# Third rounding buffer for the first row of adjacency tiles, overlaid on the weight slots, with the residue splits redistributed between the Vector engine and GpSimd

A Trainium2 kernel in raw Bass, reviewed for correctness before it was run.

## The reference

~~~python
import numpy as np
import jax
import jax.numpy as jnp
def _softmax(x, axis=-1):
    return jax.nn.softmax(x, axis=axis)
def _gelu(x):
    return jax.nn.gelu(x, approximate=True)
def _silu(x):
    return jax.nn.silu(x)
def _sigmoid(x):
    return jax.nn.sigmoid(x)
def _layernorm(x, axis=-1, eps=1e-05):
    m = jnp.mean(x, axis=axis, keepdims=True)
    v = jnp.var(x, axis=axis, keepdims=True)
    return (x - m) / jnp.sqrt(v + eps)
def _scatter_add(tgt, idx, src, axis=0):
    return tgt.at[idx].add(src)
def _segment_sum(src, seg, n):
    return jax.ops.segment_sum(src, seg, n)
kernel_name = 'mk_adj_resnorm_d2_adj_r2_c0c3eb'
def setup_inputs(seed: int=0):
    np.random.seed(seed)
    _w = jnp.asarray
    def _rec_inputs():
        import jax
        import jax.numpy as jnp
        _gk = jax.random.key(seed)
        x = -8.776e-05 + 1 * jax.random.normal(jax.random.fold_in(_gk, 1), (4096, 128), jnp.float32)
        _a = jax.random.bernoulli(jax.random.fold_in(_gk, 2), 0.000976562, (4096, 4096))
        _a = jnp.logical_or(_a, jnp.eye(4096, dtype=bool))
        _af = _a.astype(jnp.float32)
        _af = _af * jax.random.uniform(jax.random.fold_in(_gk, 3), (4096, 4096), jnp.float32, 0.05, 1)
        adj = _af
        return (x, adj)
    x, adj = _rec_inputs()
    def _L0_gnn_setup():
        import jax, jax.numpy as jnp
        import numpy as np
        N = 10000
        D = 128
        F = 128
        K = F // 8
        key = jax.random.key(seed)
        k1, k2, k3, k4, k5 = jax.random.split(key, 5)
        h = jax.random.normal(k1, (N, D), dtype=jnp.float32)
        adj = jax.random.uniform(k2, (N, N), dtype=jnp.float32)
        W1 = jax.random.normal(k3, (D, K), dtype=jnp.float32) * 0.05
        W2 = jax.random.normal(k4, (K, D, F), dtype=jnp.float32) * 0.05
        b = jax.random.normal(k5, (K, F), dtype=jnp.float32) * 0.05
        return {'h': h, 'adj': adj, 'W1': W1, 'W2': W2, 'b': b}
    _L0_gnn_all = _L0_gnn_setup()
    _L0_gnn_in = {k: v for k, v in _L0_gnn_all.items() if k in ('W1', 'W2', 'b')}
    del _L0_gnn_all
    def _L1_gnn_setup():
        import jax, jax.numpy as jnp
        import numpy as np
        N = 4096
        D = 128
        CUTOFF = 1.0
        MU = 1.0
        SIGMA = 0.5
        def sensitivity(r, mu, sigma):
            return jnp.exp(-(1.0 / r - 1.0 / mu) ** 2 / (2.0 * sigma * sigma))
        key = jax.random.key(seed)
        k_z, k_d, k_w = jax.random.split(key, 3)
        z = jax.random.normal(k_z, (N, D), dtype=jnp.float32)
        dist_matrix = jax.random.uniform(k_d, (N, N), dtype=jnp.float32) * 2.0 + 0.05
        W = jax.random.normal(k_w, (D, D), dtype=jnp.float32)
        B = jnp.zeros((D,), dtype=jnp.float32)
        return {'z': z, 'dist_matrix': dist_matrix, 'W': W, 'B': B}
    _L1_gnn_all = _L1_gnn_setup()
    _L1_gnn_in = {k: v for k, v in _L1_gnn_all.items() if k in ('W', 'B')}
    del _L1_gnn_all
    return {'x': x, 'adj': adj, 'L0_gnn_W1': _L0_gnn_in['W1'], 'L0_gnn_W2': _L0_gnn_in['W2'], 'L0_gnn_b': _L0_gnn_in['b'], 'L1_gnn_W': _L1_gnn_in['W'], 'L1_gnn_B': _L1_gnn_in['B']}
def reference(x, adj, L0_gnn_W1, L0_gnn_W2, L0_gnn_b, L1_gnn_W, L1_gnn_B):
    import jax
    import jax.numpy as jnp
    def _L0_gnn_ref(h, adj, W1, W2, b):
        import jax, jax.numpy as jnp
        import numpy as np
        N = 10000
        D = 128
        F = 128
        K = F // 8
        node = h @ W1
        hw = jnp.einsum('nc,kcf->nkf', h, W2)
        x = jnp.einsum('nk,nkf->nf', node, hw)
        x = adj @ x
        x = x + node @ b
        return jax.nn.relu(x)
    def _L1_gnn_ref(z, dist_matrix, W, B):
        import jax, jax.numpy as jnp
        import numpy as np
        N = 4096
        D = 128
        CUTOFF = 1.0
        MU = 1.0
        SIGMA = 0.5
        def sensitivity(r, mu, sigma):
            return jnp.exp(-(1.0 / r - 1.0 / mu) ** 2 / (2.0 * sigma * sigma))
        msg = z @ W + B
        sens = sensitivity(dist_matrix, MU, SIGMA)
        weights = jnp.where(dist_matrix < CUTOFF, sens, 0.0)
        return weights @ msg
    x = _layernorm(x + _L0_gnn_ref(x, adj, L0_gnn_W1, L0_gnn_W2, L0_gnn_b), axis=-1)
    x = _layernorm(x + _L1_gnn_ref(x, adj, L1_gnn_W, L1_gnn_B), axis=-1)
    return x
_drawn_inputs = setup_inputs
def setup_inputs(seed=0):
    import zlib
    import numpy as np
    out = dict(_drawn_inputs(seed))
    spreads = {'L1_gnn_B': (0.0, 0.592)}
    factors = {}
    for name, (base, spread) in spreads.items():
        noise = np.random.default_rng([zlib.crc32(name.encode()), seed]).standard_normal(out[name].shape)
        drawn = base * np.exp(spread * noise) if base else spread * noise
        out[name] = jnp.asarray(drawn.astype(out[name].dtype))
    for name, factor in factors.items():
        out[name] = (out[name] * factor).astype(out[name].dtype)
    return out
~~~

## The kernel before

This version passed the check below.

~~~python
from contextlib import ExitStack
import concourse.bass as bass
from concourse import mybir
F32 = mybir.dt.float32
F32R = mybir.dt.float32r
ALU = mybir.AluOpType
ACT = mybir.ActivationFunctionType
P = 128
CH = 4
BW = CH * P
EPS = 1e-5
TINY = 2.0 ** -60
SCALE_STEP = 0
ACT_ROUNDS = (0, 2, 4, 6)
VECTOR_SPLITS = (0, 1, 2, 3, 4, 5, 6, 7)
RING = 4
LAG = 3
LEAD = 1
SPLIT_LEAD = 3
ROW_LEAD = 5
COL_LEAD = 3
L1_BANKS = 4
EARLY = 5
HW_BANKS = (4, 2)
TAIL_LAG = 2
MEAN_LAG = 1
SQUARE_LAG = 2
SCALE_LAG = 3
def at_least(engine, semaphore, count):
    if not isinstance(count, int) or count > 0:
        engine.wait_ge(semaphore, count)
def block_of(tensor, index):
    return tensor[:, bass.ds(index * BW, BW)]
def gnn_kernel(nc, adjT, xT, W1, W1T, W2, b0, W, B, outT):
    NB = adjT.shape[0]
    K = W1.shape[1]
    D = xT.shape[0]
    N = NB * BW
    KG = CH
    QUARTERS = K // KG
    HALF = CH // 2
    GROUPS = HALF * QUARTERS
    STEPS = HALF * (K + 1)
    FOLDS = HALF * (K.bit_length() - 1)
    assert GROUPS % HW_BANKS[0] == 0 and GROUPS % HW_BANKS[1] == 0 and D == P and xT.shape[1] == N and NB % RING == 0 and NB % 2 == 0
    with ExitStack() as ctx:
        def sb(name, shape, dt=F32, stack=ctx):
            return stack.enter_context(nc.sbuf_tensor(name, shape, dt))
        def psum(name, shape, stack=ctx):
            return stack.enter_context(nc.psum_tensor(name, shape, F32))
        def sem(name):
            return ctx.enter_context(nc.semaphore(name))
        x0_hi = sb("x0_hi", [P, NB * CH, P], F32R)
        x0_lo = sb("x0_lo", [P, NB * CH, P], F32R)
        sumT = sb("sumT", [P, N])
        row_in = sb("row_in", [P, RING, CH, BW])
        col_in = sb("col_in", [P, RING, CH, BW])
        wts = sb("wts", [P, RING, CH, BW])
        x_row = sb("x_row", [P, BW])
        W_sb = sb("W_sb", [P, P])
        W1_sb = sb("W1_sb", [P, K])
        W1T_sb = sb("W1T_sb", [K, P])
        b0_sb = sb("b0_sb", [K, P])
        W1b = sb("W1b", [P, P])
        B_sb = sb("B_sb", [P, CH, P])
        mean_w = sb("mean_w", [P, P])
        node = sb("node", [P, 2, CH, K])
        with ExitStack() as first:
            W2_hi = sb("W2_hi", [P, K, P], F32R, first)
            W2_lo = sb("W2_lo", [P, K, P], F32R, first)
            x_in = sb("x_in", [P, 2, BW], F32, first)
            x_hi = sb("x_hi", [P, 2, BW], F32R, first)
            x_lo = sb("x_lo", [P, 2, BW], F32R, first)
            x0_acc = sb("x0_acc", [P, 2, CH, P], F32, first)
            part_acc = sb("part_acc", [P, HALF, 2, P], F32, first)
            prods = sb("prods", [P, HALF, K, P], F32, first)
        adj_hi = sb("adj_hi", [P, 2, CH, BW], F32R)
        adj_lo = sb("adj_lo", [P, 2, CH, BW], F32R)
        y = sb("y", [P, BW])
        yc = sb("yc", [P, BW])
        sq = sb("sq", [P, BW])
        rstd = sb("rstd", [P, BW])
        x1T = sb("x1T", [P, BW])
        msg = sb("msg", [P, CH, P])
        W2_in = wts[:, 0, :, :].rearrange("p c (k f) -> p (c k) f", f=P)
        sq_f = [row_in[:, s, 0, :] for s in range(2)]
        rstd_f = [row_in[:, s, 1, :] for s in range(2)]
        acc_ps = psum("acc_ps", [P, BW])
        mean_ps = psum("mean_ps", [P, BW])
        node_ps = [acc_ps[:, 0:CH * K], mean_ps[:, 0:CH * K]]
        w1b_ps = mean_ps[:, CH * K:CH * K + P]
        with ExitStack() as first:
            hw_ps = [psum(f"hw_ps_{half}", [P, banks, KG, P], first) for half, banks in enumerate(HW_BANKS)]
        l1_ps = psum("l1_ps", [P, L1_BANKS, BW])
        var_ps = psum("var_ps", [P, BW])
        msg_ps = psum("msg_ps", [P, CH, P])
        mean_f = [mean_ps[:, :], msg_ps[:, :, :].rearrange("p c f -> p (c f)")]
        var_f = [var_ps[:, :], acc_ps[:, :]]
        const_in = sem("const_in")
        w1_in = sem("w1_in")
        w2_in = sem("w2_in")
        x_in_sem = [sem(f"x_in_{s}") for s in range(2)]
        x_row_in = sem("x_row_in")
        row_tile_in = [sem(f"row_tile_in_{s}") for s in range(RING)]
        col_tile_in = [sem(f"col_tile_in_{s}") for s in range(RING)]
        mean_w_filled = sem("mean_w_filled")
        sum_cleared = sem("sum_cleared")
        w1b_made = sem("w1b_made")
        w1b_copied = sem("w1b_copied")
        w2_hi_made = sem("w2_hi_made")
        w2_lo_made = sem("w2_lo_made")
        x_hi_made = sem("x_hi_made")
        x_lo_made = sem("x_lo_made")
        node_made = sem("node_made")
        node_copied = sem("node_copied")
        hw_made = [sem(f"hw_made_{h}") for h in range(2)]
        prods_made = sem("prods_made")
        fold_step = sem("fold_step")
        sum_step = sem("sum_step")
        x0_hi_made = sem("x0_hi_made")
        x0_lo_made = sem("x0_lo_made")
        adj_hi_made = [sem(f"adj_hi_made_{s}") for s in range(2)]
        adj_lo_made = [sem(f"adj_lo_made_{s}") for s in range(2)]
        row_tile_done = sem("row_tile_done")
        acc_done = sem("acc_done")
        y_made = sem("y_made")
        mean_made = sem("mean_made")
        yc_made = sem("yc_made")
        sq_made = sem("sq_made")
        var_made = sem("var_made")
        ln_var_made = sem("ln_var_made")
        rstd_made = sem("rstd_made")
        x1_made = sem("x1_made")
        x1_added = sem("x1_added")
        msg_made = sem("msg_made")
        msg_copied = sem("msg_copied")
        ln_made = sem("ln_made")
        inv_made = sem("inv_made")
        square_made = sem("square_made")
        exp_made = sem("exp_made")
        wts_made = sem("wts_made")
        col_tile_done = sem("col_tile_done")
        sum_added = sem("sum_added")
        out_made = sem("out_made")
        out_stored = sem("out_stored")
        CONSTS = 4 * 16
        def row_tile_count(r, g):
            return 16 * (NB // RING * r + g // RING + 1)
        def numbered(c, u):
            return NB * c + u, u % RING, u % NB, c + u // NB
        def exists(r, g):
            return not isinstance(r, int) or 0 <= NB * r + g < NB * NB
        def is_early(c, u):
            return isinstance(c, int) and NB * c + u < RING
        def tail_tiles(g):
            if g == LAG - 2:
                return list(range(g - LAG, g - TAIL_LAG + 1))
            return [g - (LAG if g < LAG - 2 else TAIL_LAG)]
        def dve_steps(n):
            return KG * (n + 1) + (n + 1) // QUARTERS
        def lo_count(r, g):
            return NB // 2 * r + g // 2 + 1
        block = ctx.enter_context(nc.Block())
        @block.sync
        def _(sp):
            def load_row_tile(r, g):
                at_least(sp, adj_lo_made[g % 2], lo_count(r, g - RING))
                sp.dma_start(row_in[:, g % RING, :, :], adjT[r + g // NB, g % NB]).then_inc(row_tile_in[g % RING], 16)
            def load_col_tile(c, u):
                t, slot, j, col = numbered(c, u)
                at_least(sp, wts_made, t - RING + 1)
                sp.dma_start(col_in[:, slot, :, :], adjT[j, col]).then_inc(col_tile_in[slot], 16)
            def load_x_row(r):
                at_least(sp, y_made, r)
                sp.dma_start(x_row[:, :], block_of(xT, r)).then_inc(x_row_in, 16)
            def load_x(pair, s):
                g = pair * 2 + s
                at_least(sp, x_lo_made, g - 1)
                at_least(sp, node_made, g - 1)
                sp.dma_start(x_in[:, s, :], block_of(xT, g)).then_inc(x_in_sem[s], 16)
            sp.dma_start(W2_in, W2.rearrange("k c f -> c k f")).then_inc(w2_in, 16)
            load_x(0, 0)
            sp.dma_start(W1_sb[:, :], W1).then_inc(w1_in, 16)
            load_x(0, 1)
            sp.dma_start(W1T_sb[:, :], W1T).then_inc(const_in, 16)
            sp.dma_start(b0_sb[:, :], b0).then_inc(const_in, 16)
            sp.dma_start(W_sb[:, :], W).then_inc(const_in, 16)
            sp.dma_start(B_sb[:, :, :], B).then_inc(const_in, 16)
            load_x_row(0)
            for s in range(2):
                load_x(1, s)
            for g in range(RING):
                load_row_tile(0, g)
                load_col_tile(0, g)
            with sp.Fori(2, NB // 2) as pair:
                for s in range(2):
                    load_x(pair, s)
            for g in range(RING, ROW_LEAD):
                load_row_tile(0, g)
            def loads(r):
                if not isinstance(r, int) or 0 < r < NB:
                    load_x_row(r)
                for g in range(NB):
                    if exists(r, g + ROW_LEAD):
                        load_row_tile(r, g + ROW_LEAD)
                    if exists(r - 1, g + COL_LEAD) and not is_early(r - 1, g + COL_LEAD):
                        load_col_tile(r - 1, g + COL_LEAD)
            for r in (0, 1):
                loads(r)
            with sp.Fori(2, NB - 1) as r:
                loads(r)
            for r in (NB - 1, NB):
                loads(r)
            for j in range(NB):
                sp.wait_ge(out_made, j + 1)
                sp.dma_start(block_of(outT, j), block_of(sumT, j)).then_inc(out_stored, 16)
            sp.wait_ge(out_stored, 16 * NB)
        @block.tensor
        def _(pe):
            def node_product(pair, s):
                g = pair * 2 + s
                pe.wait_ge(x_in_sem[s], 16 * (pair + 1))
                at_least(pe, node_copied, g - 1)
                for c in range(CH):
                    mm = pe.matmul(node_ps[s][:, c * K:(c + 1) * K], x_in[:, s, c * P:(c + 1) * P], W1_sb[:, :],
                                   start=True, stop=True)
                mm.then_inc(node_made, 1)
            def hidden(pair, s):
                g = pair * 2 + s
                pe.wait_ge(x_lo_made, g + 1)
                for n in range(GROUPS):
                    for half in range(2):
                        c = HALF * half + n // QUARTERS
                        q = n % QUARTERS
                        banks = HW_BANKS[half]
                        if half == 0:
                            at_least(pe, sum_step, (g - int(n < banks)) * STEPS + dve_steps((n - banks) % GROUPS))
                        else:
                            at_least(pe, prods_made, g * GROUPS + n + 1 - banks)
                        out = hw_ps[half][:, n % banks, :, :]
                        nodes = slice(c * P, (c + 1) * P)
                        ks = slice(q * KG, (q + 1) * KG)
                        pe.matmul(out, x_hi[:, s, nodes], W2_hi[:, ks, :], start=True, stop=False)
                        pe.matmul(out, x_hi[:, s, nodes], W2_lo[:, ks, :], start=False, stop=False)
                        pe.matmul(out, x_lo[:, s, nodes], W2_hi[:, ks, :], start=False,
                                  stop=True).then_inc(hw_made[half], 1)
            def first_stage(pair, s):
                if not isinstance(pair, int) or pair * 2 + s + 1 < NB:
                    node_product(pair + s, 1 - s)
                hidden(pair, s)
            def row_tile(r, g):
                if g == 0:
                    at_least(pe, y_made, r)
                if isinstance(r, int) and r == 0:
                    pe.wait_ge(x0_lo_made, g + 1)
                pe.wait_ge(adj_lo_made[g % 2], lo_count(r, g))
                for c in range(CH):
                    k, s = g * CH + c, g % 2
                    pe.matmul(acc_ps[:, :], x0_hi[:, k, :], adj_hi[:, s, c, :], start=(g == 0 and c == 0), stop=False)
                    pe.matmul(acc_ps[:, :], x0_lo[:, k, :], adj_hi[:, s, c, :], start=False, stop=False)
                    mm = pe.matmul(acc_ps[:, :], x0_hi[:, k, :], adj_lo[:, s, c, :], start=False, stop=False)
                mm.then_inc(row_tile_done, 1)
            def node_bias(r):
                pe.wait_ge(x_row_in, 16 * (r + 1))
                pe.matmul(acc_ps[:, :], W1b[:, :], x_row[:, :], start=False, stop=True).then_inc(acc_done, 1)
            def mean(r):
                pe.wait_ge(y_made, r + 1)
                pe.matmul(mean_ps[:, :], mean_w[:, :], y[:, :], start=True, stop=True).then_inc(mean_made, 1)
            def variance(r):
                pe.wait_ge(sq_made, r + 1)
                pe.matmul(var_ps[:, :], mean_w[:, :], sq[:, :], start=True, stop=True).then_inc(var_made, 1)
            def messages(r):
                pe.wait_ge(x1_made, r + 1)
                for c in range(CH):
                    mm = pe.matmul(msg_ps[:, c, :], x1T[:, c * P:(c + 1) * P], W_sb[:, :], start=True, stop=True)
                mm.then_inc(msg_made, 1)
            def col_tile(c, u):
                t, slot, j, col = numbered(c, u)
                if j == 0:
                    pe.wait_ge(msg_copied, col + 1)
                at_least(pe, sum_added, t - L1_BANKS + 1)
                pe.wait_ge(wts_made, t + 1)
                for k in range(CH):
                    mm = pe.matmul(l1_ps[:, j % L1_BANKS, :], msg[:, k, :], wts[:, slot, k, :],
                                   start=(k == 0), stop=(k == CH - 1))
                mm.then_inc(col_tile_done, 1)
            def row(r):
                before = not isinstance(r, int) or r > 0
                for g in range(NB):
                    if before and g == LAG - 1:
                        messages(r - 1)
                    row_tile(r, g)
                    if g == NB - 1:
                        node_bias(r)
                    if exists(r - 1, g - LAG):
                        col_tile(r - 1, g - LAG)
                    if before and g == 0:
                        variance(r - 1)
                    if g == NB - 1:
                        mean(r)
            def tail(g):
                if g == LAG - 1:
                    messages(NB - 1)
                for u in tail_tiles(g):
                    if u < NB:
                        col_tile(NB - 1, u)
                if g == 0:
                    variance(NB - 1)
                i = g - TAIL_LAG - MEAN_LAG
                if 0 <= i < NB:
                    pe.wait_ge(sum_added, NB * (NB - 1) + i + 1)
                    pe.matmul(mean_f[i % 2], mean_w[:, :], block_of(sumT, i),
                              start=True, stop=True).then_inc(mean_made, 1)
                i = g - TAIL_LAG - SCALE_LAG
                if 0 <= i < NB:
                    pe.wait_ge(sq_made, NB + i + 1)
                    pe.matmul(var_f[i % 2], mean_w[:, :], sq_f[i % 2],
                              start=True, stop=True).then_inc(var_made, 1)
            pe.wait_ge(w1_in, 16)
            node_product(0, 0)
            pe.wait_ge(const_in, CONSTS)
            pe.matmul(w1b_ps, W1T_sb[:, :], b0_sb[:, :], start=True, stop=True).then_inc(w1b_made, 1)
            pe.wait_ge(w2_lo_made, 1)
            pe.wait_ge(w1b_copied, 1)
            for s in range(2):
                first_stage(0, s)
            with pe.Fori(1, NB // 2 - 1) as pair:
                for s in range(2):
                    first_stage(pair, s)
            for s in range(2):
                first_stage(NB // 2 - 1, s)
            pe.wait_ge(mean_w_filled, 1)
            for r in (0, 1):
                row(r)
            with pe.Fori(2, NB - 1) as r:
                row(r)
            row(NB - 1)
            for g in range(NB + TAIL_LAG + SCALE_LAG):
                tail(g)
        @block.scalar
        def _(act):
            def copy_node(g, s):
                act.wait_ge(node_made, g + 1)
                at_least(act, sum_step, (g - 1) * STEPS)
                at_least(act, prods_made, (g - 1) * GROUPS)
                act.activation(node[:, s, :, :], node_ps[s].rearrange("p (c k) -> p c k", k=K),
                               ACT.Copy).then_inc(node_copied, 1)
            def first_stage(pair, s):
                g = pair * 2 + s
                if not isinstance(pair, int) or g + 1 < NB:
                    copy_node(g + 1, 1 - s)
                act.wait_ge(node_copied, g + 1)
                for n in range(GROUPS):
                    c2, q = n // QUARTERS, n % QUARTERS
                    act.wait_ge(hw_made[1], g * GROUPS + n + 1)
                    if q == 0:
                        at_least(act, fold_step, (g - 1) * FOLDS + (c2 + 1) * FOLDS // HALF)
                    for kk in range(KG):
                        k = q * KG + kk
                        op = act.activation(prods[:, c2, k, :], hw_ps[1][:, n % HW_BANKS[1], kk, :], ACT.Copy,
                                            scale=node[:, s, HALF + c2, k:k + 1])
                    op.then_inc(prods_made, 1)
            def take_ln(c, u):
                t, slot, _, _ = numbered(c, u)
                act.wait_ge(col_tile_in[slot], 16 * (NB // RING * c + u // RING + 1))
                at_least(act, col_tile_done, t - RING + 1)
                act.activation(wts[:, slot, :, :], col_in[:, slot, :, :], ACT.Ln, bias=TINY).then_inc(ln_made, 1)
            def take_inverse(c, u):
                t, slot, _, _ = numbered(c, u)
                act.wait_ge(ln_made, t + 1)
                act.activation(wts[:, slot, :, :], wts[:, slot, :, :], ACT.Exp, scale=-1.0).then_inc(inv_made, 1)
            def take_exp(c, u):
                t, slot, _, _ = numbered(c, u)
                act.wait_ge(square_made, t + 1)
                act.activation(wts[:, slot, :, :], wts[:, slot, :, :], ACT.Exp, bias=-2.0,
                               scale=-2.0).then_inc(exp_made, 1)
            def round_adj(r, g):
                act.wait_ge(row_tile_in[g % RING], row_tile_count(r, g))
                at_least(act, row_tile_done, NB * r + g - 1)
                act.activation(adj_hi[:, g % 2, :, :], row_in[:, g % RING, :, :],
                               ACT.Copy).then_inc(adj_hi_made[g % 2], 1)
            def square(n, into, centred):
                act.wait_ge(yc_made, n + 1)
                act.activation(into, centred, ACT.Square).then_inc(sq_made, 1)
            def inverse_root(n, into, variance):
                act.wait_ge(var_made, n + 1)
                act.activation(into, variance, ACT.Ln, bias=EPS).then_inc(ln_var_made, 1)
                act.wait_ge(ln_var_made, n + 1)
                act.activation(into, into, ACT.Exp, scale=-0.5).then_inc(rstd_made, 1)
            act.preload_act_table_set("natural_log_exp_and_others")
            copy_node(0, 0)
            for s in range(2):
                first_stage(0, s)
            with act.Fori(1, NB // 2 - 1) as pair:
                for s in range(2):
                    first_stage(pair, s)
            for s in range(2):
                first_stage(NB // 2 - 1, s)
            for half in range(2):
                act.wait_ge(hw_made[half], NB * GROUPS)
            for g in range(SPLIT_LEAD):
                if g in ACT_ROUNDS:
                    round_adj(0, g)
            def row(r):
                before = not isinstance(r, int) or r > 0
                for g in range(NB):
                    c, u = (r - 1, g + LEAD) if before else (0, g + LEAD - EARLY)
                    starts = exists(c, u) and not (before and is_early(c, u))
                    if starts:
                        take_ln(c, u)
                    if before and g == 0:
                        inverse_root(r - 1, rstd[:, :], var_ps[:, :])
                    if starts:
                        take_inverse(c, u)
                    if g == NB - 1:
                        square(r, sq[:, :], yc[:, :])
                    if exists(c, u - 1) and not (before and is_early(c, u)):
                        take_exp(c, u - 1)
                    if exists(r, g + SPLIT_LEAD) and (g + SPLIT_LEAD) % NB in ACT_ROUNDS:
                        round_adj(r, g + SPLIT_LEAD)
            def tail(g):
                u = g + LEAD
                if u < NB:
                    take_ln(NB - 1, u)
                if g == 0:
                    inverse_root(NB - 1, rstd[:, :], var_ps[:, :])
                if u < NB:
                    take_inverse(NB - 1, u)
                if u - 1 < NB:
                    take_exp(NB - 1, u - 1)
                i = g - TAIL_LAG - SCALE_LAG
                if 0 <= i < NB:
                    inverse_root(NB + i, rstd_f[i % 2], var_f[i % 2])
            for r in (0, 1):
                row(r)
            with act.Fori(2, NB - 1) as r:
                row(r)
            row(NB - 1)
            for g in range(NB + TAIL_LAG + SCALE_LAG):
                tail(g)
        @block.vector
        def _(dve):
            def round_x(pair, s):
                g = pair * 2 + s
                dve.wait_ge(x_in_sem[s], 16 * (pair + 1))
                for half in range(2):
                    at_least(dve, hw_made[half], (g - 1) * GROUPS)
                dve.tensor_copy(x_hi[:, s, :], x_in[:, s, :]).then_inc(x_hi_made, 1)
                dve.wait_ge(x_hi_made, g + 1)
                dve.tensor_tensor(x_lo[:, s, :], x_in[:, s, :], x_hi[:, s, :], ALU.subtract).then_inc(x_lo_made, 1)
            def sum_over_k(g, s):
                dve.wait_ge(node_copied, g + 1)
                at_least(dve, x0_lo_made, g - 1)
                for n in range(GROUPS):
                    c, q = n // QUARTERS, n % QUARTERS
                    dve.wait_ge(hw_made[0], g * GROUPS + n + 1)
                    for kk in range(KG):
                        k = q * KG + kk
                        acc = part_acc[:, c, k % 2, :]
                        hw = hw_ps[0][:, n % HW_BANKS[0], kk, :]
                        scale = node[:, s, c, k:k + 1]
                        step = g * STEPS + c * (K + 1) + k
                        if k < 2:
                            dve.tensor_scalar(acc, hw, scale, None, ALU.mult).then_inc(sum_step, 1)
                        else:
                            dve.wait_ge(sum_step, step - 1)
                            dve.scalar_tensor_tensor(out=acc, in0=hw, scalar=scale, in1=acc, op0=ALU.mult,
                                                     op1=ALU.add).then_inc(sum_step, 1)
                    if q == QUARTERS - 1:
                        dve.wait_ge(sum_step, g * STEPS + c * (K + 1) + K)
                        dve.tensor_tensor(x0_acc[:, s, c, :], part_acc[:, c, 0, :], part_acc[:, c, 1, :],
                                          ALU.add).then_inc(sum_step, 1)
            def round_x0(g, s):
                dve.wait_ge(sum_step, (g + 1) * STEPS)
                dve.wait_ge(fold_step, (g + 1) * FOLDS)
                dve.tensor_copy(x0_hi[:, bass.ds(g * CH, CH), :], x0_acc[:, s, :, :]).then_inc(x0_hi_made, 1)
                dve.wait_ge(x0_hi_made, g + 1)
                dve.tensor_tensor(x0_lo[:, bass.ds(g * CH, CH), :], x0_acc[:, s, :, :],
                                  x0_hi[:, bass.ds(g * CH, CH), :], ALU.subtract).then_inc(x0_lo_made, 1)
            def first_stage(pair, s):
                g = pair * 2 + s
                if not isinstance(pair, int) or g + 1 < NB:
                    round_x(pair + s, 1 - s)
                sum_over_k(g, s)
                if not isinstance(pair, int) or g > 0:
                    round_x0(g - 1, 1 - s)
            def mask(c, u):
                t, slot, _, _ = numbered(c, u)
                dve.wait_ge(exp_made, t + 1)
                dve.scalar_tensor_tensor(out=wts[:, slot, :, :].rearrange("p c n -> p (c n)"),
                                         in0=col_in[:, slot, :, :].rearrange("p c n -> p (c n)"), scalar=1.0,
                                         in1=wts[:, slot, :, :].rearrange("p c n -> p (c n)"), op0=ALU.is_lt,
                                         op1=ALU.mult).then_inc(wts_made, 1)
            def take_square(c, u):
                t, slot, _, _ = numbered(c, u)
                dve.wait_ge(inv_made, t + 1)
                w = wts[:, slot, :, :].rearrange("p c n -> p (c n)")
                dve.scalar_tensor_tensor(out=w, in0=w, scalar=2.0, in1=w, op0=ALU.subtract,
                                         op1=ALU.mult).then_inc(square_made, 1)
            def round_adj(r, g):
                dve.wait_ge(row_tile_in[g % RING], row_tile_count(r, g))
                at_least(dve, row_tile_done, NB * r + g - 1)
                dve.tensor_copy(adj_hi[:, g % 2, :, :], row_in[:, g % RING, :, :]).then_inc(adj_hi_made[g % 2], 1)
            def split_adj(r, g):
                dve.wait_ge(adj_hi_made[g % 2], lo_count(r, g))
                dve.tensor_tensor(adj_lo[:, g % 2, :, :], row_in[:, g % RING, :, :], adj_hi[:, g % 2, :, :],
                                  ALU.subtract).then_inc(adj_lo_made[g % 2], 1)
            def residual(r):
                dve.wait_ge(acc_done, r + 1)
                dve.scalar_tensor_tensor(out=y[:, :], in0=acc_ps[:, :], scalar=0.0, in1=x_row[:, :], op0=ALU.max,
                                         op1=ALU.add).then_inc(y_made, 1)
            def centre(r):
                dve.wait_ge(mean_made, r + 1)
                dve.tensor_tensor(yc[:, :], y[:, :], mean_ps[:, :], ALU.subtract).then_inc(yc_made, 1)
            def scale_row(r):
                dve.wait_ge(rstd_made, r + 1)
                dve.tensor_tensor(x1T[:, :], yc[:, :], rstd[:, :], ALU.mult).then_inc(x1_made, 1)
                dve.wait_ge(x1_made, r + 1)
                if isinstance(r, int) and r == 0:
                    dve.wait_ge(sum_cleared, 1)
                at_least(dve, sum_added, r * NB + SCALE_STEP - LAG + 1)
                dve.tensor_tensor(block_of(sumT, r), block_of(sumT, r), x1T[:, :], ALU.add).then_inc(x1_added, 1)
            def copy_messages(r):
                dve.wait_ge(msg_made, r + 1)
                dve.tensor_tensor(msg[:, :, :], msg_ps[:, :, :], B_sb[:, :, :], ALU.add).then_inc(msg_copied, 1)
            def add_part(c, u):
                t, _, j, col = numbered(c, u)
                dve.wait_ge(col_tile_done, t + 1)
                if isinstance(c, int) and c == 0 and u == 0:
                    dve.wait_ge(sum_cleared, 1)
                at_least(dve, x1_added, c + int(u + LAG > SCALE_STEP))
                at_least(dve, sum_added, col * NB)
                dve.tensor_tensor(block_of(sumT, j), l1_ps[:, j % L1_BANKS, :], block_of(sumT, j),
                                  ALU.add).then_inc(sum_added, 1)
            dve.wait_ge(w2_in, 16)
            dve.tensor_copy(W2_hi[:, :, :], W2_in).then_inc(w2_hi_made, 1)
            round_x(0, 0)
            dve.wait_ge(w2_hi_made, 1)
            dve.tensor_tensor(W2_lo[:, :, :], W2_in, W2_hi[:, :, :], ALU.subtract).then_inc(w2_lo_made, 1)
            dve.wait_ge(w1b_made, 1)
            dve.tensor_copy(W1b[:, :], w1b_ps).then_inc(w1b_copied, 1)
            for s in range(2):
                first_stage(0, s)
            with dve.Fori(1, NB // 2 - 1) as pair:
                for s in range(2):
                    first_stage(pair, s)
            for s in range(2):
                first_stage(NB // 2 - 1, s)
            for half in range(2):
                dve.wait_ge(hw_made[half], NB * GROUPS)
            split_adj(0, 0)
            round_adj(0, 1)
            round_x0(NB - 1, 1)
            dve.wait_ge(x0_lo_made, NB)
            split_adj(0, 1)
            def row(r):
                before = not isinstance(r, int) or r > 0
                for g in range(NB):
                    c, u = (r - 1, g + LEAD) if before else (0, g + LEAD - EARLY)
                    if not before and g + 2 < NB and g + 2 in VECTOR_SPLITS:
                        split_adj(r, g + 2)
                    if exists(r - 1, g - LAG):
                        add_part(r - 1, g - LAG)
                    if before and g == LAG - 1:
                        copy_messages(r - 1)
                    if exists(c, u - 2) and not (before and is_early(c, u)):
                        mask(c, u - 2)
                    if g == NB - 1:
                        centre(r)
                    if exists(r, g + SPLIT_LEAD) and (g + SPLIT_LEAD) % NB not in ACT_ROUNDS:
                        round_adj(r, g + SPLIT_LEAD)
                    if g == NB - 2:
                        residual(r)
                    if before and g == SCALE_STEP:
                        scale_row(r - 1)
                    if exists(c, u) and not (before and is_early(c, u)):
                        take_square(c, u)
            def tail(g):
                def add_parts():
                    for u in tail_tiles(g):
                        if u < NB:
                            add_part(NB - 1, u)
                u = g + LEAD
                if u - 2 < NB:
                    mask(NB - 1, u - 2)
                i = g - TAIL_LAG - SQUARE_LAG
                if 0 <= i < NB:
                    dve.wait_ge(mean_made, NB + i + 1)
                    dve.tensor_tensor(block_of(sumT, i), block_of(sumT, i), mean_f[i % 2],
                                      ALU.subtract).then_inc(yc_made, 1)
                if g < TAIL_LAG:
                    add_parts()
                if g == SCALE_STEP:
                    scale_row(NB - 1)
                if g == TAIL_LAG - 1:
                    copy_messages(NB - 1)
                if u < NB:
                    take_square(NB - 1, u)
                if g >= TAIL_LAG:
                    add_parts()
                i = g - TAIL_LAG - SCALE_LAG
                if 0 <= i < NB:
                    dve.wait_ge(rstd_made, NB + i + 1)
                    dve.tensor_tensor(block_of(sumT, i), block_of(sumT, i), rstd_f[i % 2],
                                      ALU.mult).then_inc(out_made, 1)
            for r in (0, 1):
                row(r)
            with dve.Fori(2, NB - 1) as r:
                row(r)
            row(NB - 1)
            for g in range(NB + TAIL_LAG + SCALE_LAG):
                tail(g)
        @block.gpsimd
        def _(pool):
            def fold(g, s):
                at_least(pool, x0_lo_made, g - 1)
                step = g * FOLDS
                for c2 in range(HALF):
                    pool.wait_ge(prods_made, g * GROUPS + (c2 + 1) * QUARTERS)
                    left = K // 2
                    while left:
                        out = x0_acc[:, s, HALF + c2:HALF + c2 + 1, :] if left == 1 else prods[:, c2, 0:left, :]
                        if left < K // 2:
                            pool.wait_ge(fold_step, step)
                        pool.tensor_tensor(out, prods[:, c2, 0:left, :], prods[:, c2, left:2 * left, :],
                                           ALU.add).then_inc(fold_step, 1)
                        step = step + 1
                        left //= 2
            def first_stage(pair, s):
                g = pair * 2 + s
                fold(g, s)
            def split_adj(r, g):
                s = g % 2
                pool.wait_ge(adj_hi_made[s], lo_count(r, g))
                pool.tensor_tensor(adj_lo[:, s, :, :], row_in[:, g % RING, :, :], adj_hi[:, s, :, :],
                                   ALU.subtract).then_inc(adj_lo_made[s], 1)
            pool.memset(mean_w[:, :], 1.0 / D).then_inc(mean_w_filled, 1)
            pool.memset(sumT[:, :], 0.0).then_inc(sum_cleared, 1)
            for s in range(2):
                first_stage(0, s)
            with pool.Fori(1, NB // 2 - 1) as pair:
                for s in range(2):
                    first_stage(pair, s)
            for s in range(2):
                first_stage(NB // 2 - 1, s)
            for g in range(NB):
                if g not in VECTOR_SPLITS:
                    split_adj(0, g)
            with pool.Fori(1, NB) as r:
                for g in range(NB):
                    split_adj(r, g)
            for i in range(NB):
                pool.wait_ge(yc_made, NB + i + 1)
                pool.tensor_tensor(sq_f[i % 2], block_of(sumT, i), block_of(sumT, i), ALU.mult).then_inc(sq_made, 1)
def kernel(x, adj, L0_gnn_W1, L0_gnn_W2, L0_gnn_b, L1_gnn_W, L1_gnn_B):
    import numpy as np
    import concourse.bacc as bacc
    from concourse.bass_utils import run_bass_kernel_spmd
    x, adj, W1, W2, b0, W, B = (np.asarray(a) for a in (x, adj, L0_gnn_W1, L0_gnn_W2, L0_gnn_b, L1_gnn_W, L1_gnn_B))
    n, d = x.shape
    blocks = n // BW
    adjT = adj.reshape(blocks, BW, blocks, CH, P).transpose(0, 2, 4, 3, 1)
    arrays = {
        "adjT": adjT, "xT": x.T, "W1": W1, "W1T": W1.T, "W2": W2, "b0": b0, "W": W,
        "B": np.broadcast_to(B, (P, CH, d)),
    }
    arrays = {f"{name}_dram": np.ascontiguousarray(a) for name, a in arrays.items()}
    nc = bacc.Bacc("TRN2", target_bir_lowering=False, num_devices=1)
    args = [nc.dram_tensor(name, a.shape, mybir.dt.from_np(a.dtype), kind="ExternalInput").ap()
            for name, a in arrays.items()]
    outT = nc.dram_tensor("outT_dram", (d, n), F32, kind="ExternalOutput").ap()
    gnn_kernel(nc, *args, outT)
    result = run_bass_kernel_spmd(nc, [arrays], core_ids=[0])
    return np.ascontiguousarray(result.results[0]["outT_dram"].T)
~~~

## The change

In row 0 the adjacency tiles rotate through three high/low buffer pairs instead of two, so that rounding and splitting run further ahead of the matmuls. The third pair costs no SBUF: it is placed where `wts` slots 2 and 3 will lie, and `W2_in` becomes its own tensor over slot 0. The Vector engine splits each of its tiles right after the rounding step, three tiles ahead, and also takes tiles 9 and 11 from GpSimd while the pipeline fills. `take_ln` waits for the last row-0 use of the borrowed slots before it writes them.

~~~diff
--- before.py
+++ after.py
@@ -11,9 +11,9 @@
 EPS = 1e-5
 TINY = 2.0 ** -60
 SCALE_STEP = 0
 ACT_ROUNDS = (0, 2, 4, 6)
-VECTOR_SPLITS = (0, 1, 2, 3, 4, 5, 6, 7)
+VECTOR_SPLITS = (0, 1, 2, 3, 4, 5, 6, 7, 9, 11)
 RING = 4
 LAG = 3
 LEAD = 1
 SPLIT_LEAD = 3
@@ -54,8 +54,13 @@
         x0_lo = sb("x0_lo", [P, NB * CH, P], F32R)
         sumT = sb("sumT", [P, N])
         row_in = sb("row_in", [P, RING, CH, BW])
         col_in = sb("col_in", [P, RING, CH, BW])
+        with ExitStack() as first:
+            W2_in = sb("W2_in", [P, K, P], F32, first)
+            sb("slot_1", [P, CH, BW], F32, first)
+            row0_hi = sb("row0_hi", [P, CH, BW], F32R, first)
+            row0_lo = sb("row0_lo", [P, CH, BW], F32R, first)
         wts = sb("wts", [P, RING, CH, BW])
         x_row = sb("x_row", [P, BW])
         W_sb = sb("W_sb", [P, P])
         W1_sb = sb("W1_sb", [P, K])
@@ -81,9 +86,8 @@
         sq = sb("sq", [P, BW])
         rstd = sb("rstd", [P, BW])
         x1T = sb("x1T", [P, BW])
         msg = sb("msg", [P, CH, P])
-        W2_in = wts[:, 0, :, :].rearrange("p c (k f) -> p (c k) f", f=P)
         sq_f = [row_in[:, s, 0, :] for s in range(2)]
         rstd_f = [row_in[:, s, 1, :] for s in range(2)]
         acc_ps = psum("acc_ps", [P, BW])
         mean_ps = psum("mean_ps", [P, BW])
@@ -147,8 +151,16 @@
         def row_tile_count(r, g):
             return 16 * (NB // RING * r + g // RING + 1)
         def numbered(c, u):
             return NB * c + u, u % RING, u % NB, c + u // NB
+        def parts(r, g):
+            if isinstance(r, int) and r == 0 and g < NB:
+                if g % 3 == 2:
+                    return row0_hi[:, :, :], row0_lo[:, :, :]
+                return adj_hi[:, g % 3, :, :], adj_lo[:, g % 3, :, :]
+            return adj_hi[:, g % 2, :, :], adj_lo[:, g % 2, :, :]
+        def parts_used(r, g):
+            return NB * r + g - (2 if isinstance(r, int) and r == 0 and g < NB else 1)
         def exists(r, g):
             return not isinstance(r, int) or 0 <= NB * r + g < NB * NB
         def is_early(c, u):
             return isinstance(c, int) and NB * c + u < RING
@@ -177,9 +189,9 @@
                 g = pair * 2 + s
                 at_least(sp, x_lo_made, g - 1)
                 at_least(sp, node_made, g - 1)
                 sp.dma_start(x_in[:, s, :], block_of(xT, g)).then_inc(x_in_sem[s], 16)
-            sp.dma_start(W2_in, W2.rearrange("k c f -> c k f")).then_inc(w2_in, 16)
+            sp.dma_start(W2_in[:, :, :], W2.rearrange("k c f -> c k f")).then_inc(w2_in, 16)
             load_x(0, 0)
             sp.dma_start(W1_sb[:, :], W1).then_inc(w1_in, 16)
             load_x(0, 1)
             sp.dma_start(W1T_sb[:, :], W1T).then_inc(const_in, 16)
@@ -253,13 +265,14 @@
                     at_least(pe, y_made, r)
                 if isinstance(r, int) and r == 0:
                     pe.wait_ge(x0_lo_made, g + 1)
                 pe.wait_ge(adj_lo_made[g % 2], lo_count(r, g))
+                hi, lo = parts(r, g)
                 for c in range(CH):
-                    k, s = g * CH + c, g % 2
-                    pe.matmul(acc_ps[:, :], x0_hi[:, k, :], adj_hi[:, s, c, :], start=(g == 0 and c == 0), stop=False)
-                    pe.matmul(acc_ps[:, :], x0_lo[:, k, :], adj_hi[:, s, c, :], start=False, stop=False)
-                    mm = pe.matmul(acc_ps[:, :], x0_hi[:, k, :], adj_lo[:, s, c, :], start=False, stop=False)
+                    k = g * CH + c
+                    pe.matmul(acc_ps[:, :], x0_hi[:, k, :], hi[:, c, :], start=(g == 0 and c == 0), stop=False)
+                    pe.matmul(acc_ps[:, :], x0_lo[:, k, :], hi[:, c, :], start=False, stop=False)
+                    mm = pe.matmul(acc_ps[:, :], x0_hi[:, k, :], lo[:, c, :], start=False, stop=False)
                 mm.then_inc(row_tile_done, 1)
             def node_bias(r):
                 pe.wait_ge(x_row_in, 16 * (r + 1))
                 pe.matmul(acc_ps[:, :], W1b[:, :], x_row[:, :], start=False, stop=True).then_inc(acc_done, 1)
@@ -363,8 +376,10 @@
             def take_ln(c, u):
                 t, slot, _, _ = numbered(c, u)
                 act.wait_ge(col_tile_in[slot], 16 * (NB // RING * c + u // RING + 1))
                 at_least(act, col_tile_done, t - RING + 1)
+                if isinstance(c, int) and c == 0 and u in (2, 3):
+                    act.wait_ge(row_tile_done, 6)
                 act.activation(wts[:, slot, :, :], col_in[:, slot, :, :], ACT.Ln, bias=TINY).then_inc(ln_made, 1)
             def take_inverse(c, u):
                 t, slot, _, _ = numbered(c, u)
                 act.wait_ge(ln_made, t + 1)
@@ -375,10 +390,10 @@
                 act.activation(wts[:, slot, :, :], wts[:, slot, :, :], ACT.Exp, bias=-2.0,
                                scale=-2.0).then_inc(exp_made, 1)
             def round_adj(r, g):
                 act.wait_ge(row_tile_in[g % RING], row_tile_count(r, g))
-                at_least(act, row_tile_done, NB * r + g - 1)
-                act.activation(adj_hi[:, g % 2, :, :], row_in[:, g % RING, :, :],
+                at_least(act, row_tile_done, parts_used(r, g))
+                act.activation(parts(r, g)[0], row_in[:, g % RING, :, :],
                                ACT.Copy).then_inc(adj_hi_made[g % 2], 1)
             def square(n, into, centred):
                 act.wait_ge(yc_made, n + 1)
                 act.activation(into, centred, ACT.Square).then_inc(sq_made, 1)
@@ -498,14 +513,14 @@
                 dve.scalar_tensor_tensor(out=w, in0=w, scalar=2.0, in1=w, op0=ALU.subtract,
                                          op1=ALU.mult).then_inc(square_made, 1)
             def round_adj(r, g):
                 dve.wait_ge(row_tile_in[g % RING], row_tile_count(r, g))
-                at_least(dve, row_tile_done, NB * r + g - 1)
-                dve.tensor_copy(adj_hi[:, g % 2, :, :], row_in[:, g % RING, :, :]).then_inc(adj_hi_made[g % 2], 1)
+                at_least(dve, row_tile_done, parts_used(r, g))
+                dve.tensor_copy(parts(r, g)[0], row_in[:, g % RING, :, :]).then_inc(adj_hi_made[g % 2], 1)
             def split_adj(r, g):
                 dve.wait_ge(adj_hi_made[g % 2], lo_count(r, g))
-                dve.tensor_tensor(adj_lo[:, g % 2, :, :], row_in[:, g % RING, :, :], adj_hi[:, g % 2, :, :],
-                                  ALU.subtract).then_inc(adj_lo_made[g % 2], 1)
+                hi, lo = parts(r, g)
+                dve.tensor_tensor(lo, row_in[:, g % RING, :, :], hi, ALU.subtract).then_inc(adj_lo_made[g % 2], 1)
             def residual(r):
                 dve.wait_ge(acc_done, r + 1)
                 dve.scalar_tensor_tensor(out=y[:, :], in0=acc_ps[:, :], scalar=0.0, in1=x_row[:, :], op0=ALU.max,
                                          op1=ALU.add).then_inc(y_made, 1)
@@ -532,12 +547,12 @@
                 at_least(dve, sum_added, col * NB)
                 dve.tensor_tensor(block_of(sumT, j), l1_ps[:, j % L1_BANKS, :], block_of(sumT, j),
                                   ALU.add).then_inc(sum_added, 1)
             dve.wait_ge(w2_in, 16)
-            dve.tensor_copy(W2_hi[:, :, :], W2_in).then_inc(w2_hi_made, 1)
+            dve.tensor_copy(W2_hi[:, :, :], W2_in[:, :, :]).then_inc(w2_hi_made, 1)
             round_x(0, 0)
             dve.wait_ge(w2_hi_made, 1)
-            dve.tensor_tensor(W2_lo[:, :, :], W2_in, W2_hi[:, :, :], ALU.subtract).then_inc(w2_lo_made, 1)
+            dve.tensor_tensor(W2_lo[:, :, :], W2_in[:, :, :], W2_hi[:, :, :], ALU.subtract).then_inc(w2_lo_made, 1)
             dve.wait_ge(w1b_made, 1)
             dve.tensor_copy(W1b[:, :], w1b_ps).then_inc(w1b_copied, 1)
             for s in range(2):
                 first_stage(0, s)
@@ -552,14 +567,13 @@
             round_adj(0, 1)
             round_x0(NB - 1, 1)
             dve.wait_ge(x0_lo_made, NB)
             split_adj(0, 1)
+            split_adj(0, 2)
             def row(r):
                 before = not isinstance(r, int) or r > 0
                 for g in range(NB):
                     c, u = (r - 1, g + LEAD) if before else (0, g + LEAD - EARLY)
-                    if not before and g + 2 < NB and g + 2 in VECTOR_SPLITS:
-                        split_adj(r, g + 2)
                     if exists(r - 1, g - LAG):
                         add_part(r - 1, g - LAG)
                     if before and g == LAG - 1:
                         copy_messages(r - 1)
@@ -568,8 +582,10 @@
                     if g == NB - 1:
                         centre(r)
                     if exists(r, g + SPLIT_LEAD) and (g + SPLIT_LEAD) % NB not in ACT_ROUNDS:
                         round_adj(r, g + SPLIT_LEAD)
+                    if isinstance(r, int) and NB * r + g + SPLIT_LEAD in VECTOR_SPLITS:
+                        split_adj(r, g + SPLIT_LEAD)
                     if g == NB - 2:
                         residual(r)
                     if before and g == SCALE_STEP:
                         scale_row(r - 1)
@@ -643,11 +659,11 @@
                     first_stage(pair, s)
             for s in range(2):
                 first_stage(NB // 2 - 1, s)
             for g in range(NB):
-                if g not in VECTOR_SPLITS:
-                    split_adj(0, g)
-            with pool.Fori(1, NB) as r:
+                if NB + g not in VECTOR_SPLITS:
+                    split_adj(1, g)
+            with pool.Fori(2, NB) as r:
                 for g in range(NB):
                     split_adj(r, g)
             for i in range(NB):
                 pool.wait_ge(yc_made, NB + i + 1)
~~~

## The check

The check is the build for the chip, then a run in the instruction-level simulator with its race detector on. The run must end, and the outputs must be finite and agree with the reference within bounds. The ways it can end:

A. it passes
B. a data race: two accesses to the same memory (SBUF, PSUM or DRAM) that nothing orders, a PSUM bank conflict among them
C. a semaphore race: a wait that different increments can meet, or an increment or clear that is not ordered with a wait and can change what the wait sees
D. deadlock or hang: instructions wait on each other for ever, whether the build finds the cycle, the simulator stops, or the run times out
E. NaN or inf turns up in an output or on the way
F. wrong values: finite, but they differ from the reference by more than the check allows
G. a read of memory that was never written or still holds another tile's data, or an access out of bounds
H. the build refuses the kernel: no space, an operand or instruction that the hardware rules do not allow, or a check of the builder such as low-precision accumulation
I. the chip stops the program with an error

## The review, before the run

Here NB = 8, and t = 8r + g numbers the row tiles.

**Overlay.** `W2_in`, `slot_1`, `row0_hi` and `row0_lo` are 8 KiB per partition each, together exactly the 32 KiB of `wts`. They are freed before `wts` is allocated, the scheme already used for `W2_hi` and `adj_hi`. So `row0_hi` is slot 2 and `row0_lo` is slot 3, and peak SBUF does not change. `slot_1` is never accessed.

**Rotation in row 0.** Tiles 0 to 7 use A0, A1, R, A0, A1, R, A0, A1. From tile 8 on, `g % 2` gives A0, A1 and so on.
- Tiles 3 to 7 replace tile t-3, which needs `row_tile_done >= t-2`; `parts_used` gives that.
- Tile 8 takes A0 from tile 6 and waits for 7. Tile 9 takes A1 from tile 7 and waits for 8. Calls with r = 0 and g >= 8 fall through to the two-buffer branch in both helpers.
- Tile 2 needs no wait, since no first-stage tensor lies on R.

**Low half.** `split_adj` has no `row_tile_done` wait of its own. Odd tiles inherit it from the Vector engine's own `round_adj`. Even tiles inherit it from ScalarE's rounding through `adj_hi_made[0]`. PE's wait on `adj_lo_made` covers the split's read of the high half.

**Handing R to `wts`.** Tile 5 is its last user. PE finishes it at `row_tile_done` = 6, after waiting for `adj_lo_made[1] >= 3`. `take_ln(0, 2)` and `take_ln(0, 3)` are traced only in row 0, with integer arguments, so `act.wait_ge(row_tile_done, 6)` is emitted. ScalarE has already waited for 7 in `round_adj(0, 8)`. Slot 0 stays ordered through `w2_lo_made` and `hw_made`.

**First-stage overlay.** `adj_hi` lies on `W2_hi` and `W2_lo`; both rounding engines first wait for all 64 of each `hw_made`. `adj_lo[1]` covers `x_lo` and `x0_acc`; `split_adj(0, 1)` still follows `x0_lo_made >= NB`. The new early `split_adj(0, 2)` writes only R.

**Semaphore counts.** The Vector engine splits 0, 1, 2 before the loop, 3 to 7 at row-0 steps 0 to 4, 9 at step 6 and 11 at row-1 step 0. GpSimd does 8, 10, 12 to 15, then rows 2 to 7. Each tile is split once.
- `adj_hi_made[0]` is raised only by ScalarE and `adj_hi_made[1]` only by the Vector engine.
- `adj_lo_made[0]` passes to GpSimd at tile 8. That rounding waits for tile 6, whose PE work waited for count 4.
- `adj_lo_made[1]` passes at tile 13. Its rounding waits for `row_tile_done >= 12`, hence for tile 11's split at count 6. No wait can be met by the wrong increment.

**Input ring.** Tile t reloads `row_in[t % 4]` after the split of t-4. Tile 13 waits for `lo_count(1, 1)` = 5, which is now the Vector engine's split of tile 9.

**Deadlock.** This place deserves the least trust.
- Step 1: split 4 needs ScalarE's round 4, which needs tile 1 done and the load released by split 0.
- Step 3: split 6 needs round 6, which needs tile 3 done and the load released by split 2.
- Step 6: round 9 needs tile 7 done; split 7 was issued at step 4. `residual(0)` follows, as before.
- ScalarE's `take_exp(0, 1)` needs the square of Vector step 5, which does not wait on step 6.
- Row 1, step 0: round 11 needs tile 9 done, behind `variance(0)`. That needs `square(0)`, which ScalarE issues before `round_adj(0, 10)`. Split 11 then waits only on the same engine's rounding.
- No cycle was found.

**Shapes, dtypes, numerics.** `parts` gives [P, CH, BW] F32R operands, and `hi[:, c, :]` is [P, BW]. Matmul order and the arithmetic are unchanged. GpSimd's own `split_adj` keeps `g % 2`, correct because it only sees r >= 1.

Chances: A 91%, B 3%, C 1%, D 2%, E 0.5%, F 1%, G 0.5%, H 1%, I 0%.
Forecast: A.

## The result

The version passed the check.

## An earlier try

An earlier version of this change deadlocked:

~~~text
DeadlockException: Deadlock detected!
simulate(): machine quiescent with 46 timeline(s) still parked — deadlock:
  core 0 I-1002: parked on DeviceAcquire { device: Engine { engine: PE, component: WAIT_STAGE }, role: OTHER, parts: DeviceParts { mask: 65535, mode: 0 } }
  core 0 I-1002: parked on SemWait { wait: SyncWait { sync_type: semaphore, id: 140, ant_name: Some("sq_made"), wait_mode: sem_ge_imm, wait_value: Some(1), wait_reg: None }, receive_overhead_ns: 29 }
  core 0 I-1004: parked on DeviceAcquire { device: Engine { engine: PE, component: WAIT_STAGE }, role: OTHER, parts: DeviceParts { mask: 65535, mode: 0 } }
  core 0 I-1005: parked on DeviceAcquire { device: Engine { engine: PE, component: WAIT_STAGE }, role: OTHER, parts: DeviceParts { mask: 65535, mode: 0 } }
  core 0 I-1006: parked on DeviceAcquire { device: Engine { engine: PE, component: WAIT_STAGE }, role: OTHER, parts: DeviceParts { mask: 65535, mode: 0 } }
  core 0 I-1007: parked on DeviceAcquire { device: Engine { engine: PE, component: WAIT_STAGE }, role: OTHER, parts: DeviceParts { mask: 65535, mode: 0 } }
[cut]
~~~

From that version to this one:

~~~diff
--- before.py
+++ after.py
@@ -20,7 +20,7 @@
 ROW_LEAD = 5
 COL_LEAD = 3
 L1_BANKS = 4
-EARLY = 4
+EARLY = 5
 HW_BANKS = (4, 2)
 TAIL_LAG = 2
 MEAN_LAG = 1
~~~

## Which parts matter

Each of these was run through the same check:

- the change without its part at lines 379 to 507 (from `at_least(act, row_tile_done, NB * r + g - 1)`) of the kernel before: read memory that it had not written, or went out of bounds ("RuntimeError: Attempt to read data for sbuf tensor row0_hi (id: 13) accessed memory that's uninitialized")

## Why

With NB = 8, the risk lies in the third buffer pair, its hand-over to `wts`, and the order of work around the end of row 0.

**Writers and readers of the third pair.** `parts(r, g)` names the operands for both `round_adj` functions, the Vector engine's `split_adj` and PE's `row_tile`. The run without the part at lines 379 to 507 kept the new `row_tile` but put back the old rounding and splitting code. PE then read `row0_hi`, which nothing had written, and the run stopped with "accessed memory that's uninitialized". All the users have to move together.

**Reuse inside row 0.** Tile g replaces tile g-3, so `parts_used` subtracts 2 for r = 0 and g < 8. Tile 8 goes back to two buffers: it replaces tile 6 and waits for `row_tile_done` >= 7. Without the `g < NB` test in `parts_used`, tile 8 would wait for only 6 and could overwrite data that tile 6 still reads (not run). The low half inherits the same wait through `adj_hi_made`, or through the Vector engine's own rounding.

**Semaphores.** In row 0 the buffers rotate by `g % 3`, but the counts keep `g % 2`. Each parity still rises in tile order: the Vector engine splits 0 to 7, 9 and 11, and GpSimd splits the rest.

**Hand-over to `wts`.** `row0_hi` and `row0_lo` lie under slots 2 and 3, and tile 5 is their last user. `take_ln(0, 2)` is in row-0 step 6. `round_adj(0, 8)` on the same engine, in step 5, has already waited for `row_tile_done` >= 7. The explicit `act.wait_ge(row_tile_done, 6)` is therefore already covered in this version. With EARLY = 4, `take_ln(0, 2)` moves to step 5, ahead of `round_adj(0, 8)`, and the explicit wait would matter. No run leaves it out.

**How many weight tiles start in row 0.** The earlier try differs only in `EARLY`. In row 0, u = g + LEAD - EARLY, so NB + LEAD - EARLY tiles start there. EARLY = 5 gives 4, exactly RING. EARLY = 4 gives 5, and tile 4 starts in step 7.

The code order in the earlier try is as follows.
- ScalarE, row-0 step 7: `take_ln(0, 4)`, `take_inverse`, `square(0, ...)`, `take_exp`, `round_adj(0, 10)`.
- PE, row 1: `row_tile(1, 0)` and `variance(0)` in step 0; `col_tile(0, 0)` in step 3.
- Sync engine, `loads(1)`, g = 1: `load_row_tile(1, 6)`, then `load_col_tile(0, 4)`.

`take_ln(0, 4)` waits for the second load of column slot 0 and for `col_tile_done` >= 1. The load stands behind row tile 14, which needs tile 10 split. Tile 10's rounding comes later on ScalarE, so that is one cycle. The `col_tile_done` count needs `col_tile(0, 0)`, which stands behind `variance(0)`. `variance(0)` waits for `sq_made` >= 1, and `square(0)` also comes later on ScalarE, so that is a second cycle.

The dump shows a PE wait on `sq_made` with value 1. `variance(0)` is the only wait on `sq_made` with that value: the later calls of `variance` wait for 2 to 8, and the waits for the final normalisation start at 9. ScalarE's own parked line is not among those printed, so its half is read from the code. Row 1 would also have started tile 4 a second time, because `is_early` covers only t < RING.

With EARLY = 5, step 7 starts tile 3, whose load is issued before the main loop and whose `col_tile_done` count is 0. `square(0)` can then run.

**Not settled.** No run leaves out, on its own, the `g < NB` boundary, the explicit `take_ln` wait, or the move of tiles 9 and 11 to the Vector engine. Nothing shown says how much time the third pair saves.

## On a chip

The pass gives no chip timing, and no chip run is shown. The Trainium skill's page "SBUF — State Buffer" says that a Vector instruction with two SBUF inputs contends with a GpSimd instruction that reads SBUF and that one fully blocks the other, so the gain from sharing the splits between those two engines has to be measured.

## The review in hindsight

The forecast was right. The deciding steps were the tile-by-tile rotation, in particular that calls with "r = 0 and g >= 8 fall through to the two-buffer branch in both helpers", and the finding that ScalarE "has already waited for 7" before it writes slot 2.

There is one real gap, in the part the review trusted least. It wrote that `variance(0)` "needs `square(0)`, which ScalarE issues before `round_adj(0, 10)`", which names what follows `square(0)`. It did not name what stands before it in the same step, namely `take_ln` and `take_inverse` of tile g + LEAD - EARLY. In this version that is tile 3, which is harmless. One step of `EARLY` makes it tile 4, and that version deadlocked. Counting NB + LEAD - EARLY = 4 = RING would have closed the point.

## What to carry to other kernels

Where an engine starts the next stage's work early, count how many items start before the first consumer can release a slot, and compare that with the ring size; here one item more deadlocked the kernel. In a deadlock check, list what stands before the needed increment on its own engine as well as what stands after it. When a buffer rotation changes, make every writer and reader take its operand from one helper: with the new reader and the old writers, PE read memory that was never written.
